# A change to a kernel

A Trainium2 kernel in raw Bass. Each change is traced through the code before it is run; then its result is given, and at the end why.

## The inputs

The reference program's inputs, by name, type and shape:

~~~text
L0_attn_x: float32 [8, 1024, 256]
L0_attn_Wq: float32 [256, 256]
L0_attn_Wk: float32 [256, 256]
L0_attn_Wv: float32 [256, 256]
L0_attn_Wo: float32 [256, 256]
L0_ffn_q_node_w: float32 [15, 256]
L0_ffn_q_node_b: float32 [15]
L0_ffn_q_w1: float32 [16, 256, 64]
L0_ffn_q_b1: float32 [16, 64]
L0_ffn_q_w2: float32 [16, 64, 256]
L0_ffn_q_b2: float32 [16, 256]
L0_ffn_k_node_w: float32 [15, 256]
L0_ffn_k_node_b: float32 [15]
L0_ffn_k_w1: float32 [16, 256, 64]
L0_ffn_k_b1: float32 [16, 64]
L0_ffn_k_w2: float32 [16, 64, 256]
L0_ffn_k_b2: float32 [16, 256]
L0_ffn_v_node_w: float32 [15, 256]
L0_ffn_v_node_b: float32 [15]
L0_ffn_v_w1: float32 [16, 256, 64]
L0_ffn_v_b1: float32 [16, 64]
L0_ffn_v_w2: float32 [16, 64, 256]
L0_ffn_v_b2: float32 [16, 256]
~~~

## The kernel

This version passes the check below. Parts that the changes do not touch are left out, as marked.

~~~python
from contextlib import ExitStack
import concourse.bass as bass
from concourse import mybir
from concourse.alu_op_type import AluOpType as ALU
ACT = mybir.ActivationFunctionType
F32 = mybir.dt.float32
F32R = mybir.dt.float32r
BF16 = mybir.dt.bfloat16
P = 128
LN_EPS = 1e-5
B, S, C = 8, 1024, 256
HEADS, DH = 16, 16
WIN = 64
HALO = WIN // 2
QT = S // P
NBLK = S // WIN
GH = 8
DV = DH + 1
# ... lines 19 to 22 left out
SPLIT_ROWS = 6 * DH
ROWS = SPLIT_ROWS + 3
NETS = 3
LEAVES, LEAF_W = 16, 64
# ... lines 27 to 29 left out
TILE = 256
# ... lines 31 to 40 left out
PAGE_MORE = 10
SETUP = 2
TRANSFERS = 20
# ... lines 44 to 58 stand in the diff
LAST_TREE, LAST_PLACE, LAST_SCATTER, EARLY_SCATTERS = 0, 7, 25, 6
MAX_AT = (18, 34, 50, 66)
# ... lines 61 to 71 stand in the diff
NODES_AT = (42, 58, 74, 90)
# ... lines 73 to 79 stand in the diff
        "T": 1 <= u < 2 * B,
        "q": 0 <= u + 1 < 2 * B, "k": 0 <= u + 1 < 2 * B, "d": 0 <= u + 1 < 2 * B,
        "X": b + 1 < B,
        "V": 0 <= b < B, "S": 0 <= b < B,
# ... lines 84 to 87 left out
def names_at(b, g):
    if (b, g) in LAST_JOBS:
        return LAST_JOBS[b, g][0]
    return JOBS[g] if b < B else []
# ... lines 92 to 95 left out
def before(kinds, b, g, j):
    n = 0
    for bb in range(-1, B + 2):
        for gg in (0, 1):
            for jj, name in enumerate(names_at(bb, gg)):
                if (bb, gg, jj) >= (b, g, j):
                    return n
                if name[0] in kinds and present(name, bb, gg):
                    n += 1
    return n
ALL_JOBS = "TqkXVSORK"
SPLIT_JOBS = "TqkXR"
def wait(eng, sem, value):
    if isinstance(value, int) and value <= 0:
        return
    eng.wait_ge(sem, value)
def alone(eng):
    eng.nop(nofuse=True)
# ... lines 114 to 119 left out
class Shared:
    def __init__(self, nc, ctx):
        def sb(name, shape, dt=F32):
            return ctx.enter_context(nc.sbuf_tensor(name, shape, dt))
        self.xs = [nc.dram_tensor(f"sorted_x{n}", (IN_ROWS, C), F32).ap() for n in range(NETS)]
        self.ident = sb("ident", [P, P])
# ... lines 126 to 133 left out
    def place_weights(self, slot0):
        def at(name, offset, shape, dt=F32):
# ... lines 136 to 139 left out
    def weight_transfer(self, eng, net, s, k, done):
        _, _, a1, c1, a2, c2 = net
        if k < 2:
            dst = self.w1[s][:, :, 2 + k, :].bitcast(F32)
            src = a1[:, P * k:P * k + P, :].rearrange("l p h -> p l h")
        elif k < 4:
            r = 32 * (k - 2)
            dst, src = self.w1[s][r:r + 1, :, 4, :].bitcast(F32), c1.unsqueeze(0)
        elif k < 12:
            half, ls = (k - 4) // 4, slice(4 * (k % 4), 4 * (k % 4) + 4)
            dst = self.w2[s][64 * half:64 * half + 64, 1, ls].bitcast(F32)
            src = a2[ls].rearrange("l h c -> h l c")
        else:
            ls = slice(2 * (k - 12), 2 * (k - 12) + 2)
            dst = self.b2[s][:, C * ls.start:C * ls.stop]
# ... lines 155 to 160 left out
def window_attention(nc, x, w_q, w_k, w_v, w_o, nets, x1, keep):
    with ExitStack() as ctx:
        def sb(name, shape, dt=F32):
            return ctx.enter_context(nc.sbuf_tensor(name, shape, dt))
        def psum(name, shape):
            return ctx.enter_context(nc.psum_tensor(name, shape, F32))
        def sem(name):
            return ctx.enter_context(nc.semaphore(name))
        ident, neg_half, y = keep.ident, keep.neg_half, keep.y
# ... lines 170 to 183 left out
        neg_one = sb("neg_one", [P, 1])
        ident_b = sb("ident_b", [P, P], BF16)
        outside = sb("outside", [P, WIN], BF16)
        pads = sb("pads", [P, 2], BF16)
        x_in = sb("x_in", [P, QT, C])
        xt_hi = sb("xt_hi", [P, 2, XPAD], F32R)
        xt_lo = sb("xt_lo", [P, 2, XPAD], F32R)
        k_diff = d_parts[:, 2:4, :].rearrange("p a s -> p (a s)").bitcast(F32)
        rest = sb("rest", [P, S // 2])
        row_max = [sb(f"row_max{g}", [P, STEPS]) for g in (0, 1)]
# ... lines 194 to 205 stand in the diff
        rt_hi = sb("rt_hi", [P, 2, 2 * P], F32R)
        rt_lo = sb("rt_lo", [P, 2, 2 * P], F32R)
        node_raw = above[0:NETS * NODE_PAD, 3, 0:C]
# ... lines 209 to 238 left out
        earlier = sb("earlier", [P, P], BF16)
# ... lines 240 to 243 left out
        rstd = sb("rstd", [P, QT])
        p_diff = [psum(f"p_diff{i}", [P, 512]) for i in range(2)]
# ... lines 246 to 251 stand in the diff
        p_job = psum("p_job", [P, 512])
        s_w = sem("weights_loaded")
        s_const = sem("constants_step")
        s_whi = sem("weights_hi")
        s_wlo = sem("weights_lo")
# ... lines 257 to 260 left out
        s_jdone = sem("job_results_out_of_the_bank")
# ... lines 262 to 274 left out
        s_stack = [sem(f"stack_loaded{h}") for h in range(GH)]
# ... lines 276 to 281 left out
        s_e1 = sem("first_exp")
        s_ww = sem("window_weights")
# ... lines 284 to 291 stand in the diff
        s_veps = sem("var_eps_ready")
        s_rstd = sem("rstd_ready")
# ... lines 294 to 393 left out
        def late(b, g, step, lag):
            for age in (1, 0):
                w = 2 * b + g - age
                for h in range(GH):
                    if 0 <= w < 2 * B and QT * h + lag == step + STEPS * age:
                        yield w, w % 2, h
# ... lines 400 to 406 left out
        def _(sp):
# ... lines 408 to 446 left out
            def clear(i, n, r):
                wait_alone(sp, s_nz, 6)
                rows = xs[n][TILE * i:TILE * i + TILE, :].rearrange("(p j) c -> p (j c)", p=P)
# ... lines 450 to 455 left out
            def load_stack(b, g, h):
# ... lines 457 to 462 left out
                rows = slice(h, P, GH)
                half = SPLIT_ROWS // 2
# ... lines 465 to 479 left out
        def _(pool):
            n = 0
            def const(ins):
                nonlocal n
                n += 1
                ins.then_inc(s_const, 1)
            const(nc.gpsimd.memset(ident[:], 0.0))
            const(nc.gpsimd.memset(outside[:], 0.0))
            pool.wait_ge(s_const, 2)
# ... lines 489 to 492 left out
            pool.wait_ge(s_const, 4)
# ... lines 494 to 499 left out
            pool.wait_ge(s_const, 9)
            const(nc.gpsimd.memset(k_stack[SPLIT_ROWS:ROWS, :, HALO:HALO + S], 1.0))
            pool.wait_ge(s_const, 10)
            const(nc.gpsimd.memset(v_tiles[:, :, :, DH:DV], 1.0))
            pool.wait_ge(s_const, 11)
            const(nc.gpsimd.memset(v_tiles[0:HALO, 0, :, DH:DV], 0.0))
            pool.wait_ge(s_const, 12)
            const(nc.gpsimd.memset(v_tiles[HALO:64, VT - 1, :, DH:DV], 0.0))
            pool.wait_ge(s_const, 13)
            const(nc.gpsimd.memset(pads[:], 0.0))
            pool.wait_ge(s_const, 14)
            const(nc.gpsimd.memset(pads[0:HALO, 0:1], OUTSIDE))
            const(nc.gpsimd.memset(pads[P - HALO:P, 1:2], OUTSIDE))
# ... lines 513 to 518 stand in the diff
            pool.wait_ge(s_const, CONSTANTS)
            nc.gpsimd.memset(node_raw, 0.0).then_inc(s_nz, 1)
            nc.gpsimd.memset(node_b[:], 0.0).then_inc(s_nz, 1)
# ... lines 522 to 527 left out
            def table(i):
                if i < LEAVES:
                    nc.gpsimd.memset(leaf_id[:, :, i:i + 1], float(i)).then_inc(s_leaf_id, 1)
            def unit(b, g):
                u = 2 * b + g
                for s in range(STEPS):
# ... lines 534 to 547 left out
                    for j, kind, i in jobs(b, g, s, 3):
                        if kind in PROJ:
# ... lines 550 to 553 left out
                            if kind == "d":
                                pool.wait_ge(s_drest, before("d", b, g, j) + 1)
                            else:
                                pool.wait_ge(s_jdone, before(ALL_JOBS, b, g, j) + 1)
                            alone(pool)
                            nc.gpsimd.tensor_copy(parts[:, 2, cols], rest[:]).then_inc(s_mid, 1)
                            pool.wait_ge(s_mid, k + 1)
                            nc.gpsimd.tensor_tensor(parts[:, low, cols], rest[:], parts[:, 2, cols],
# ... lines 562 to 581 stand in the diff
                    if r < last:
                        pool.wait_ge(s_jdone, before(ALL_JOBS, r + 2, 0, names_at(r + 2, 0).index("K0")) + 1)
                    else:
                        pool.wait_ge(s_jdone, jobs_done + 11)
# ... lines 586 to 592 left out
                if k == 1:
                    nc.gpsimd.tensor_scalar(over[:], over[:], 1.0 / TILE, 0.5 - 0.5 / TILE,
                                            ALU.mult, ALU.add).then_inc(s_page, 1)
                if k == 2:
                    nc.gpsimd.tensor_scalar(over[:], over[:], 0.0, whole, ALU.max, ALU.add).then_inc(s_page, 1)
                if k == 3:
                    nc.gpsimd.tensor_scalar(pages, wide[0], -whole, None, ALU.add).then_inc(s_page, 1)
                if 4 <= k < 8:
                    by, of, to = 1 << (k - 4), (0, 1, 2, 1)[k - 4], (1, 2, 1, 2)[k - 4]
                    nc.gpsimd.tensor_tensor(sums[:, to, :, AHEAD - 1:AHEAD - 1 + LEAVES],
                                            sums[:, of, :, AHEAD - 1:AHEAD - 1 + LEAVES],
                                            sums[:, of, :, AHEAD - 1 - by:AHEAD - 1 - by + LEAVES],
                                            ALU.add).then_inc(s_page, 1)
                if k == 8:
                    nc.gpsimd.tensor_scalar(wide[1], first, float(TILE), None, ALU.mult).then_inc(s_page, 1)
                if k == 9:
                    nc.gpsimd.tensor_tensor(more[:], fresh[:], start, ALU.subtract).then_inc(s_page, 1)
                if k == 10:
                    nc.gpsimd.tensor_tensor(sums[:, 0, :, AHEAD - 1], first[:, :, LEAVES - 1], pages[:, :, LEAVES - 1],
                                            ALU.add).then_inc(s_page, 1)
# ... lines 613 to 616 left out
                if k == 13:
                    nc.gpsimd.tensor_tensor(base, base, step_a[:], ALU.add).then_inc(s_page, 1)
                if k == 14:
                    nc.gpsimd.tensor_scalar(wide[2], pages, float(TILE), None, ALU.mult).then_inc(s_page, 1)
                if k == 15:
                    nc.gpsimd.tensor_tensor(cap, cap, step_a[:], ALU.add).then_inc(s_page, 1)
                if k == 16:
                    nc.gpsimd.tensor_tensor(count, count, got[:], ALU.add).then_inc(s_page, 1)
                if k == 17:
                    nc.gpsimd.tensor_tensor(room, cap, count, ALU.subtract).then_inc(s_page, 1)
                if k == 18:
                    nc.gpsimd.tensor_tensor(into, count, base, ALU.add).then_inc(s_page, 1)
                if k == 19:
                    nc.gpsimd.tensor_tensor(start, cap, base, ALU.add).then_inc(s_page, 1)
            def max_rows(w, i, k):
# ... lines 632 to 639 left out
                wait(pool, s_win, GH * (w - 1) + 2 * i + 2)
                alone(pool)
                for part in range(3):
                    row = SPLIT_ROWS + part
                    pool.dma_start(q_stack[row:row + 1, 2 * i:2 * i + 2, :],
                                   m_parts[:, part, :]).then_inc(s_mrow, 16)
            def values(b, g):
                pool.wait_ge(s_jdone, before(ALL_JOBS, b, 0, JOBS[0].index("V4")) + 1)
                wait(pool, s_pv, GH * (2 * b + g - 1))
                alone(pool)
                hs = slice(GH * g, GH * g + GH)
# ... lines 651 to 667 stand in the diff
                nc.gpsimd.tensor_scalar(var_eps[:], mean_var[:, :, 1], LN_EPS, None, ALU.add).then_inc(s_veps, 1)
                pool.wait_ge(s_veps, b + 1)
                nc.gpsimd.tensor_tensor(rstd[:], var_eps[:], neg_half[:], ALU.pow).then_inc(s_rstd, 1)
            def last_spread(h):
                qs = slice(QT // 2 * h, QT // 2 * h + QT // 2)
                pool.wait_ge(s_mv, QT * last + QT // 2 * (h + 1))
                alone(pool)
                nc.gpsimd.tensor_scalar(var_eps[:, qs], mean_var[:, qs, 1], LN_EPS, None, ALU.add).then_inc(s_veps, 1)
# ... lines 676 to 695 left out
        def _(pe):
            pe.wait_ge(s_const, 3)
# ... lines 698 to 701 left out
            def rank(part):
# ... lines 703 to 706 left out
                for t in range(4 * part, 4 * part + 4):
                    ins = nc.tensor.matmul(ranks[:, t + 1:QT + 1], all_ones[:],
                                           blocks[:, t:t + 1].to_broadcast([P, QT - t, NCOL]),
                                           start=False, stop=t == QT - 1, skip_group_check=True)
                return ins
            def job(b, g, j, kind, i, part):
                u = 2 * b + g
                if part == 0:
                    wait(pe, s_jdone, before(ALL_JOBS, b, g, j))
# ... lines 716 to 722 stand in the diff
                        pe.wait_ge(s_norm, QT * (b - 2 + g) + 2 * i + 2)
                    if kind == "K":
                        pe.wait_ge(s_tree, 1 + TREE * (b - 1))
                if kind == "T":
                    for q in (2 * part, 2 * part + 1):
                        ins = nc.tensor.transpose(p_job[:, P * q:P * q + P], att[:, 4 * i + q, :], ident[:])
# ... lines 729 to 734 left out
                if kind == "X":
                    c, half = i // 2, i % 2
# ... lines 737 to 764 left out
            def unit(b, g):
                cur = 0 <= b < B
                u = 2 * b + g
                if g == 1 and b == -1:
                    pe.wait_ge(s_wlo, 4)
                    pe.wait_ge(s_whi, 4)
                    pe.wait_ge(s_const, CONSTANTS)
# ... lines 772 to 779 left out
                for s in range(STEPS):
# ... lines 781 to 793 left out
                    for part in (0, 1, 2):
                        for j, kind, i in jobs(b, g, s, part):
                            if kind != "d" and (part < 2 or kind == "S"):
                                job(b, g, j, kind, i, part)
# ... lines 798 to 808 stand in the diff
                wait(pe, s_go, k)
                if r == B - 2:
                    four_node_scores(i, p_win).then_inc(s_rn, 1)
                    return
                for t in (0, 1):
                    cols = slice(P * t, P * t + P)
# ... lines 815 to 818 left out
            def four_node_scores(p, bank):
                for t in range(4):
                    cols = slice(HALO + P * (4 * p + t), HALO + P * (4 * p + t) + P)
                    for c in (0, 1):
                        ins = three(bank[:, NCOL * t:NCOL * t + NCOL], xt_hi[:, c, cols], xt_lo[:, c, cols],
                                    node_hi[:, c, :], node_lo[:, c, :], c == 0, c == 1)
# ... lines 825 to 831 stand in the diff
                    ins.then_inc(s_jmm, 1)
                pe.wait_ge(s_above, 2 * B * STEPS)
                pe.wait_ge(s_jdone, before(ALL_JOBS, B, 1, 0))
                for i in range(4):
                    pe.wait_ge(s_jdone, jobs_done + i // 2 + 1)
# ... lines 837 to 842 left out
                pe.wait_ge(s_e1, 2 * 2 * B * GH)
                pe.wait_ge(s_go, decisions_of(last - 1))
                for p in (0, 1):
# ... lines 846 to 853 left out
                    pe.wait_ge(s_jdone, jobs_done + 2 * p + 8)
                    four_node_scores(p, bank_n[p]).then_inc(s_rn, 1)
                pe.wait_ge(s_jdone, jobs_done + 6)
# ... lines 857 to 880 left out
            def window_scores(w, o, h, half):
# ... lines 882 to 884 left out
                wait(pe, s_e1, 2 * k + half)
# ... lines 886 to 892 left out
                nc.tensor.matmul(p_win[:, edge], ident_b[:], pads[:, half:half + 1].to_broadcast([P, WIN]),
                                 start=False, stop=False, skip_group_check=True)
                for n in range(NBLK // 2):
                    i = NBLK // 2 * half + n
                    ins = nc.tensor.matmul(p_win[:, WIN * n:WIN * n + WIN], k_stack[0:ROWS, h, WIN * i:WIN * i + P],
                                           q_stack[0:ROWS, h, WIN * i:WIN * i + WIN], start=False,
                                           stop=n == NBLK // 2 - 1, skip_group_check=True)
                if half == 1:
# ... lines 901 to 925 stand in the diff
            for n in range(NETS):
                ins = nc.tensor.transpose(p_job[0:1, TAB * n:TAB * n + TAB], page_leaf[0:TAB, n:n + 1],
                                          ident[0:TAB, 0:TAB])
            ins.then_inc(s_lt, 1)
        @block.scalar
        def _(act):
# ... lines 932 to 936 left out
            def job(b, g, j, kind, i):
                u = 2 * b + g
                if kind == "d":
                    act.wait_ge(s_kdiff, before("d", b, g, j) + 1)
                    nc.scalar.activation(d_parts[:, 0, :], k_diff, ACT.Copy).then_inc(s_dhi, 1)
                    return
                act.wait_ge(s_jmm, before(ALL_JOBS, b, g, j) + 1)
                if kind == "T":
                    nc.scalar.activation(at_hi[:, 1 - g, 512 * i:512 * i + 512], p_job[:], ACT.Copy).then_inc(s_jact, 1)
# ... lines 946 to 952 left out
                if kind == "X":
                    at = HALO + 512 * (i % 2)
                    nc.scalar.activation(xt_hi[:, i // 2, at:at + 512], p_job[:], ACT.Copy).then_inc(s_jact, 1)
# ... lines 956 to 964 left out
                if kind == "V":
# ... lines 966 to 969 left out
                    nc.scalar.activation(
                        v_tiles[:, 2 * i:2 * i + n, :, 0:DH],
                        p_job[:, 0:C * n].rearrange("p (t h d) -> p t h d", d=DH, h=HEADS),
                        ACT.Copy).then_inc(s_jdone, 1)
            def unit(b, g):
# ... lines 975 to 979 left out
                for s in range(STEPS):
# ... lines 981 to 992 left out
                    for half in (0, 1):
                        for w, o, h in late(b, g, s, EXP_LAGS[half]):
                            first_exponential(GH * w + h, h, half)
                    for w, o, h in late(b, g, s, EXP2_LAG):
                        second_exponential(GH * w + h, h)
            def first_exponential(k, h, half):
# ... lines 999 to 1009 stand in the diff
                    nc.scalar.activation(at_hi[:, 1, 512 * i:512 * i + 512], bank_t[i][:], ACT.Copy).then_inc(s_jact, 1)
                act.wait_ge(s_rn, decisions_of(last - 1))
# ... lines 1012 to 1018 left out
        def _(dve):
            nc.vector.memset(xt_hi[:, :, 0:HALO].bitcast(F32), 0.0)
# ... lines 1021 to 1027 stand in the diff
            for w in range(4):
                dve.wait_ge(s_whi, w + 1)
                for a in (0, 1):
# ... lines 1031 to 1036 stand in the diff
                    dve.wait_ge(s_dhi, before("d", b, g, j) + 1)
                    dve.wait_ge(s_parts, before(PROJ, b, g, j))
                    nc.vector.tensor_tensor(rest[:], k_diff, d_parts[:, 0, :], ALU.subtract).then_inc(s_drest, 1)
                elif kind in SPLIT_JOBS:
                    dve.wait_ge(s_jact, before(SPLIT_JOBS, b, g, j) + 1)
                else:
                    dve.wait_ge(s_jmm, before(ALL_JOBS, b, g, j) + 1)
                if kind == "T":
                    nc.vector.tensor_tensor(at_lo[:, 1 - g, 512 * i:512 * i + 512], p_job[:],
                                            at_hi[:, 1 - g, 512 * i:512 * i + 512].bitcast(F32),
                                            ALU.subtract).then_inc(s_jdone, 1)
                if kind == "R" and b == B - 1 and g == 1:
                    nc.vector.tensor_tensor(four(xt_lo, i), p_job[:].rearrange("p (c n) -> p c n", c=2),
                                            four(xt_hi, i).bitcast(F32), ALU.subtract).then_inc(s_jdone, 1)
                elif kind == "R":
                    nc.vector.tensor_tensor(rt_lo[:], p_job[:].rearrange("p (c n) -> p c n", c=2),
                                            rt_hi[:].bitcast(F32), ALU.subtract).then_inc(s_jdone, 1)
                if kind == "K":
                    wait(dve, s_parts, before(PROJ, b, g, j))
                    rows_of_ranks(b - 2).then_inc(s_jdone, 1)
                if kind == "X":
                    at = HALO + 512 * (i % 2)
                    nc.vector.tensor_tensor(xt_lo[:, i // 2, at:at + 512], p_job[:],
                                            xt_hi[:, i // 2, at:at + 512].bitcast(F32),
                                            ALU.subtract).then_inc(s_jdone, 1)
                if kind in "qk":
                    if kind == "k" and i == 0:
                        dve.wait_ge(s_kfirst, before("d", b, g, j) + 1)
                    wait(dve, s_parts, before(PROJ, b, g, j))
                    parts = {"q": q_parts, "k": k_parts}[kind]
                    nc.vector.tensor_tensor(rest[:], p_job[:], parts[:, int(kind == "q"), 512 * i:512 * i + 512],
                                            ALU.subtract).then_inc(s_jdone, 1)
# ... lines 1069 to 1077 stand in the diff
                    nc.vector.tensor_tensor(y[:, (b - 1) % 2, 2 * i:2 * i + 2].rearrange("p t c -> p (t c)"), p_job[:],
                                            y[:, (b - 1) % 2, 2 * i:2 * i + 2].rearrange("p t c -> p (t c)"),
                                            ALU.add).then_inc(s_jdone, 1)
            def rows_of_ranks(r):
                wait(dve, s_place, PLACE * r)
                wait(dve, s_page, PAGE * r)
                ranks = p_job[:, 0:QT * NCOL].rearrange("p (t k) -> p t k", k=NCOL)
                nc.vector.tensor_copy(got[:], p_job[:, QT * NCOL:(QT + 1) * NCOL]).then_inc(s_pick, 1)
                nc.vector.tensor_tensor(beyond.rearrange("p (t k) -> p t k", k=NCOL), ranks,
                                        room.unsqueeze(1).to_broadcast([P, QT, NCOL]), ALU.is_ge).then_inc(s_pick, 1)
                return nc.vector.tensor_tensor(row.rearrange("p (t n) l -> p t (n l)", n=NETS), ranks,
                                               into.unsqueeze(1).to_broadcast([P, QT, NCOL]), ALU.add)
            def number_pages():
                dve.wait_ge(s_nz, 5)
                nc.vector.tensor_reduce(page_no[:], earlier[:], mybir.AxisListType.X, ALU.add).then_inc(s_state, 1)
                dve.wait_ge(s_state, 3)
                nc.vector.tensor_scalar(page_no[:], page_no[:], -1.0, float(P - 1),
                                        ALU.mult, ALU.add).then_inc(s_state, 1)
# ... lines 1096 to 1147 left out
            def last_outputs(i):
                dve.wait_ge(s_jmm, jobs_done + i + 3)
                rows = y_last[:, 2 * i:2 * i + 2].rearrange("p t c -> p (t c)")
# ... lines 1151 to 1183 left out
            def place(r, k):
# ... lines 1185 to 1204 left out
                if k == 4:
                    nc.vector.tensor_reduce(slot_more[:], row, mybir.AxisListType.X, ALU.add).then_inc(s_place, 1)
                if k == 5:
                    nc.vector.tensor_tensor(slot_f[:], slot_f[:], slot_more[:], ALU.add).then_inc(s_place, 1)
                if k == 6:
# ... lines 1210 to 1212 left out
                    nc.vector.scalar_tensor_tensor(step_b[:].rearrange("p (n l) -> p n l", l=LEAVES), first,
                                                   page_no[:, 0:1], pages, ALU.subtract, ALU.add).then_inc(s_place, 1)
                if k == 7:
                    nc.vector.scalar_tensor_tensor(step_c[:].rearrange("p (n l) -> p n l", l=LEAVES), first,
                                                   page_no[:, 0:1], leaf_id[:], ALU.is_le, ALU.mult).then_inc(s_place, 1)
                if k == 8:
                    nc.vector.scalar_tensor_tensor(step_c[:], step_b[:], 0.0, step_c[:],
                                                   ALU.is_gt, ALU.mult).then_inc(s_place, 1)
                if k == 9:
                    nc.vector.tensor_tensor(owner, owner, step_c[:], ALU.add).then_inc(s_place, 1)
            def row_stats(b, g, j, q):
                dve.wait_ge(s_jdone, before(ALL_JOBS, b, g, j) + 1)
# ... lines 1225 to 1229 left out
            def normalise(b, q):
                dve.wait_ge(s_rstd, b + 1)
                nc.vector.tensor_scalar(y[:, b % 2, q], y[:, b % 2, q], mean_var[:, q, 0:1], rstd[:, q:q + 1],
                                        ALU.subtract, ALU.mult).then_inc(s_norm, 1)
            def unit(b, g):
                cur = 0 <= b < B
                u = 2 * b + g
                if u == 0:
                    nodes_low()
# ... lines 1239 to 1244 stand in the diff
                        dve.wait_ge(s_half, k + 1)
                        alone(dve)
                        nc.vector.tensor_tensor_reduce(
                            out=above[:, s % 4], in0=p_half[s % 3][:], in1=above[:, s % 4], scale=1.0, scalar=-3.0e38,
                            op0=ALU.add, op1=ALU.max, accum_out=row_max[g][:, s:s + 1]).then_inc(s_max, 1)
                    if g == 1 and 1 <= b < B and NORM_FIRST <= s < NORM_FIRST + QT:
                        normalise(b - 1, s - NORM_FIRST)
                    for w, i, k in maxima(b, g, s, 1):
                        dve.wait_ge(s_mhi, k + 1)
                        wait(dve, s_mparts, k)
                        nc.vector.scalar_tensor_tensor(m_rest[:], p_max, -1.0, m_parts[:, 0, :],
                                                       ALU.mult, ALU.subtract).then_inc(s_mrest, 1)
# ... lines 1257 to 1275 left out
                        for k in range(TREE - 1):
                            tree(b - 2, k)
# ... lines 1278 to 1307 stand in the diff
            nc.vector.tensor_reduce(page_leaf[:], owner.rearrange("p (n l) -> p n l", n=NETS),
                                    mybir.AxisListType.X, ALU.add).then_inc(s_owned, 1)
            dve.wait_ge(s_lt, 1)
            nc.vector.tensor_copy(tile_leaf[:].rearrange("o n t -> o (n t)"), p_job[0:1, 0:NETS * TAB])
# ... lines 1312 to 1323 left out
def leaf_attention(nc, x1, nets, out, keep):
    with ExitStack() as ctx:
        def sb(name, shape, dt=F32):
            return ctx.enter_context(nc.sbuf_tensor(name, shape, dt))
        def psum(name, shape):
            return ctx.enter_context(nc.psum_tensor(name, shape, F32))
        def sem(name):
            return ctx.enter_context(nc.semaphore(name))
# ... lines 1332 to 1339 left out
        def at(name, offset, shape, dt=F32):
# ... lines 1341 to 1355 left out
        ident = keep.ident
# ... lines 1357 to 1383 left out
        s_wlo = [sem(f"weights_lo{n}") for n in range(NETS)]
# ... lines 1385 to 1412 left out
        s_av = sem("weighted_values")
        s_inv = sem("inverse_mass")
# ... lines 1415 to 1464 left out
        def value_halves(g):
            b, k = g // QT, g % QT
            at = (5, 7) if b == 0 else (3, 5)
# ... lines 1468 to 1535 left out
        def _(pe):
# ... lines 1537 to 1621 left out
            def weighted_values(g):
                b = g // QT
                pe.wait_ge(s_plo, 2 * (g + 1))
                if g % QT == 0:
                    pe.wait_ge(s_vlo, 2 * (b + 1))
                wait(pe, s_y, g)
                for t in range(QT):
                    ins = three(p_out[:, 0:C], pt_hi[:, g % 2, t, :], pt_lo[:, g % 2, t, :],
                                val_hi[b % 2][:, t, :], val_lo[b % 2][:, t, :], t == 0, t == QT - 1)
                ins.then_inc(s_av, 1)
# ... lines 1632 to 1746 left out
        def _(dve):
# ... lines 1748 to 1766 left out
            def hidden(j):
                dve.wait_ge(s_hhi, j + 1)
                rows = slice(0, LEAF_W)
# ... lines 1770 to 1868 left out
~~~

## The check

Each version is built for the chip and then run in the instruction-level simulator with its race detector on. The run must end, and the outputs must be finite and agree with the reference within bounds. A version can fail by a data race, a semaphore race, a deadlock, NaN or inf, wrong values, a read of memory that it has not written, or a refusal by the build. The simulator fills memory that was never written with NaN and refuses most reads of bytes that still belong to an earlier tile.

## Change 1, to the kernel above

~~~diff
--- before.py
+++ after.py
@@ -44,15 +44,15 @@
 SLOT = 69632
 PIECES = 6
 JOBS = {
-    0: ["V0", "V1", "V2", "R3", "V3", "V4", "S0", "q0", "q1", "k0", "k1", "d0", "T0", "T1", "K0", "X0", "X1"],
-    1: ["O0", "O1", "O2", "O3", "X2", "X3", "R0", "q0", "q1", "k0", "k1", "d0", "T0", "T1", "R1", "R2"],
+    0: ["V0", "V1", "V2", "R3", "V3", "V4", "S0", "q0", "T0", "T1", "q1", "k0", "k1", "d0", "K0", "X0", "X1"],
+    1: ["O0", "O1", "O2", "O3", "X2", "X3", "R0", "q0", "T0", "T1", "q1", "k0", "k1", "d0", "R1", "R2"],
 }
 START = {
-    0: [0, 4, 8, 12, 16, 20, 24, 28, 32, 36, 40, 44, 45, 49, 53, 57, 61],
-    1: [0, 4, 8, 12, 16, 20, 24, 28, 32, 36, 40, 44, 45, 49, 53, 61],
+    0: [0, 4, 8, 12, 16, 20, 24, 28, 32, 36, 40, 44, 48, 52, 53, 57, 61],
+    1: [0, 4, 8, 12, 16, 20, 24, 28, 32, 36, 40, 44, 48, 52, 53, 61],
 }
 LAST_JOBS = {
-    (B - 1, 1): (["O0", "O1", "O2", "O3", "R0", "R1", "R2", "R3", "T0", "T1"], [0, 4, 8, 12, 29, 33, 37, 41, 45, 49]),
+    (B - 1, 1): (["O0", "O1", "O2", "O3", "R0", "R1", "T0", "T1", "R2", "R3"], [0, 4, 8, 12, 24, 28, 32, 36, 40, 44]),
     (B, 0): (["K0"], [4]),
 }
 LAST_NODES = (42, 58)
@@ -61,11 +61,12 @@
 PROJ = "qkd"
 WIN_LAGS = (29, 31)
 EXP_LAGS, EXP2_LAG = (30, 32), 33
-BASE_LAG = 34
-PV_LAGS = (34, 35, 36, 37)
-TOTAL_LAG, PAIR_LAG = 38, 39
+PV_LAG, TOTAL_LAG, TURN_LAG, ATT_LAG = 35, 36, 39, 39
 VALUES_AT = (24, 45)
-SUM_COPY_AT = 61
+GROUPS, GROUP_ROWS = 4, 32
+GROUP_BLOCKS = NBLK // GROUPS
+TURN_ROWS = GROUP_ROWS * (GROUPS - 1) + DV
+TURN_AT = 4
 OUTSIDE = -30000.0
 STATS_LAGS = 3, 4, 5
 SPREAD_AT, NORM_FIRST = 18, 20
@@ -73,7 +74,7 @@
 TREE_AT, PLACE_AT, SCATTER_AT, SCATTER_EVERY = 27, 56, 74, 4
 PLACE_STEPS = [0, 1, 2, 13, 14, 15, 17, 65, 66, 67]
 STACK_INC = 16 * 6
-CONSTANTS = 19
+CONSTANTS = 21
 def present(name, b, g):
     u = 2 * b + g
     return {
@@ -194,12 +195,16 @@
         m_parts = sb("m_parts", [2 * QT, 3, P], BF16)
         m_rest = sb("m_rest", [2 * QT, P])
         v_tiles = sb("v_tiles", [P, VT, HEADS, DV])
-        v_win = [sb(f"v_win{g}", [P, NBLK, GH, DV]) for g in (0, 1)]
-        v_sum = [sb("v_sum0", [P, HEADS, DV]), sb("v_sum1", [P, GH, DV])]
-        w_win = sb("w_win", [P, 2, S])
-        w_raw = w_win[:].rearrange("p n (a c) -> p n a c", c=C).rearrange("p n (m a) c -> p (n m) a c", a=2)
-        total = sb("total", [P, 2, 2 * QT, DV])
-        inv = sb("inv", [P, 2, 2 * QT])
+        v_flat = [sb(f"v_win{g}", [P, NBLK * GH * DV + GROUP_ROWS - DV]) for g in (0, 1)]
+        v_win = [v[:, 0:NBLK * GH * DV].rearrange("p (i h d) -> p i h d", h=GH, d=DV) for v in v_flat]
+        v_row = sb("v_row", [P, HEADS, DV])
+        v_total = sb("v_total", [P, 2, HEADS])
+        own_row = sb("own_row", [P, GROUP_ROWS])
+        w_win = sb("w_win", [P, 2, NBLK, WIN + 1])
+        w_raw = w_win[:].rearrange("p n i j -> p (n i j)")[:, 0:2 * S].rearrange("p (w a c) -> p w a c", a=2, c=C)
+        fixed = sb("fixed_values", [P, 2, GROUP_BLOCKS])
+        total = sb("total", [P, 2, GROUP_BLOCKS * WIN])
+        inv = sb("inv", [P, 2, GROUPS])
         att = sb("att", [P, QT, P])
         at_hi = sb("at_hi", [P, 2, S], F32R)
         at_lo = sb("at_lo", [P, 2, S], F32R)
@@ -246,6 +251,8 @@
         p_half = [psum(f"p_half{i}", [P, 512]) for i in range(3)]
         p_win = psum("p_win", [P, 512])
         p_pv = psum("p_pv", [P, 512])
+        p_values = p_pv[:, 0:GROUP_BLOCKS * (WIN + 1)].rearrange("p (c j) -> p c j", j=WIN + 1)
+        p_turn = p_pv[:, 256:512].rearrange("p (n j e) -> p n j e", n=2, e=GROUP_ROWS)
         p_max = p_win[0:2 * QT, 384:512]
         p_node = p_win[:, 0:2 * NETS * NODE_PAD]
         p_raw = p_half[0][:, 0:2 * NETS * NODE_PAD]
@@ -284,8 +291,11 @@
         s_pv = sem("pv_done")
         s_tot = sem("totals")
         s_inv = sem("inverse")
-        s_att = sem("attention_pair")
-        s_vsum1 = sem("v_sum_copied")
+        s_att = sem("attention_head")
+        s_turn = sem("totals_turned")
+        s_base = sem("values_outside_the_windows")
+        s_own = sem("own_row_step")
+        s_vtot = sem("value_totals")
         s_vwin = [sem(f"v_win_loaded{g}") for g in (0, 1)]
         s_stats = sem("stats_ready")
         s_mv = sem("mean_var_ready")
@@ -513,6 +523,8 @@
             pool.wait_ge(s_const, 16)
             const(nc.gpsimd.memset(neg_one[:], -1.0))
             const(nc.gpsimd.tensor_copy(ident_b[:], ident[:]))
+            for v in v_flat:
+                const(nc.gpsimd.memset(v[:, NBLK * GH * DV:], 0.0))
             assert n == CONSTANTS - 1
             pool.wait_ge(s_const, CONSTANTS - 1)
             nc.gpsimd.memset(v_tiles[64:P, VT - 1, :, DH:DV], 0.0).then_inc(s_const, 1)
@@ -562,20 +574,12 @@
                                                     ALU.subtract).then_inc(s_parts, 1)
                             copy, of = (0, 1) if kind == "q" else (3, 2)
                             nc.gpsimd.tensor_copy(parts[:, copy, cols], parts[:, of, cols]).then_inc(s_twice, 1)
-                    for w, o, h in late(b, g, s, PAIR_LAG):
-                        if h % 2:
-                            pair(b, g, w, h // 2)
                     for r, n, t in scatters(b, g, s):
                         pool.wait_ge(s_slot, r + 1)
                         pool.wait_ge(s_clear[r], 16 * (pages_by(r) - (pages_by(r - 1) if r else 0)))
                         keep.scatter(pool, r, n, t, s_scat[r % 2])
                     for r, k in paging(b, g, s):
                         new_pages(r, k)
-                    if s == SUM_COPY_AT and g == 0 and 0 <= b < B:
-                        pool.wait_ge(s_jdone, before(ALL_JOBS, b, 0, JOBS[0].index("S0")) + 1)
-                        wait(pool, s_tot, 2 * GH * b)
-                        alone(pool)
-                        nc.gpsimd.tensor_copy(v_sum[1][:], v_sum[0][:, GH:HEADS, :]).then_inc(s_vsum1, 1)
             def new_pages(r, k):
                 if k == 0:
                     pool.wait_ge(s_state, 2)
@@ -651,17 +655,6 @@
                 pool.dma_start(v_win[g][:, 0::2], v_tiles[:, 0:VT - 1, hs]).then_inc(s_vwin[g], 16)
                 pool.dma_start(v_win[g][0:64, 1::2], v_tiles[64:P, 0:VT - 1, hs]).then_inc(s_vwin[g], 16)
                 pool.dma_start(v_win[g][64:P, 1::2], v_tiles[0:64, 1:VT, hs]).then_inc(s_vwin[g], 16)
-            def pair(b, g, w, p):
-                k = 4 * w + p
-                pool.wait_ge(s_inv, k + 1)
-                if p == 0:
-                    wait(pool, s_jdone, before(ALL_JOBS, w // 2, w % 2, names_at(w // 2, w % 2).index("T1") + 1))
-                t = total[:, p % 2].rearrange("p (a q) d -> p a q d", a=2)
-                r = inv[:, p % 2].rearrange("p (a q) -> p a q", a=2).unsqueeze(3).to_broadcast([P, 2, QT, DH])
-                dst = att[:, :, 32 * p:32 * p + 32].rearrange("p q (a d) -> p a q d", a=2)
-                for a in (0, 1):
-                    ins = nc.gpsimd.tensor_tensor(dst[:, a], t[:, a, :, 0:DH], r[:, a], ALU.mult)
-                ins.then_inc(s_att, 1)
             def spread(b):
                 pool.wait_ge(s_mv, QT * (b + 1))
                 alone(pool)
@@ -716,7 +709,7 @@
                     if j and names_at(b, g)[j - 1] == "k1":
                         wait(pe, s_kdiff, before("k", b, g, j) // 2)
                     if kind == "T":
-                        pe.wait_ge(s_att, 4 * u)
+                        pe.wait_ge(s_att, GH * u)
                     if kind == "X":
                         pe.wait_ge(s_x, 16 * (b + 2))
                     if kind == "R":
@@ -798,11 +791,10 @@
                     for half in (0, 1):
                         for w, o, hh in late(b, g, s, WIN_LAGS[half]):
                             window_scores(w, o, hh, half)
-                    for w, o, hh in late(b, g, s, BASE_LAG):
-                        minus_blocks(w, o, hh)
-                    for part in range(len(PV_LAGS)):
-                        for w, o, hh in late(b, g, s, PV_LAGS[part]):
-                            weighted_values(w, o, hh, part)
+                    for w, o, hh in late(b, g, s, TURN_LAG):
+                        turn(GH * w + hh)
+                    for w, o, hh in late(b, g, s, PV_LAG):
+                        weighted_values(w, o, hh)
             def node_scores(r, i, k):
                 pe.wait_ge(s_jdone, before(ALL_JOBS, *route_job(r, i)) + 1)
                 wait(pe, s_e1, 2 * heads_before(nodes_start(r, i)))
@@ -825,7 +817,7 @@
                 return ins
             def last_batch():
                 pe.wait_ge(s_max, 2 * B * STEPS)
-                pe.wait_ge(s_att, 4 * 2 * B)
+                pe.wait_ge(s_att, GH * 2 * B)
                 for i in (0, 1):
                     for q in range(4):
                         ins = nc.tensor.transpose(bank_t[i][:, P * q:P * q + P], att[:, 4 * i + q, :], ident[:])
@@ -901,25 +893,28 @@
                     ins.then_inc(s_win, 1)
                 else:
                     ins.then_inc(s_win0, 1)
-            def minus_blocks(w, o, h):
+            def weighted_values(w, o, h):
+                k = GH * w + h
                 if h == 0:
                     pe.wait_ge(s_vwin[o], 24 * (w - o) + 48)
-                wait(pe, s_tot, GH * w + h)
-                nc.tensor.matmul(p_pv[:, 0:2 * QT * DV].rearrange("p (i d) -> p i d", d=DV),
-                                 neg_one[:].to_broadcast([P, P]), v_win[o][:, :, h, :], start=True, stop=False,
-                                 skip_group_check=True)
-            def weighted_values(w, o, h, part):
-                k = GH * w + h
-                if part == 0:
-                    pe.wait_ge(s_ww, k + 1)
-                n = QT // len(PV_LAGS)
-                for t in range(n * part, n * part + n):
-                    ins = nc.tensor.matmul(p_pv[:, 2 * DV * t:2 * DV * t + 2 * DV].rearrange("p (n d) -> p n d", n=2),
-                                           w_win[:, h % 2, P * t:P * t + P],
-                                           v_win[o][:, 2 * t:2 * t + 2, h, :], start=False, stop=t == QT - 1,
-                                           skip_group_check=True)
-                if part == len(PV_LAGS) - 1:
-                    ins.then_inc(s_pv, 1)
+                pe.wait_ge(s_ww, k + 1)
+                wait(pe, s_tot, k)
+                for c in range(GROUP_BLOCKS):
+                    for j in range(GROUPS):
+                        i = GROUP_BLOCKS * j + c
+                        at = DV * (GH * i + h)
+                        ins = nc.tensor.matmul(p_values[GROUP_ROWS * j:GROUP_ROWS * j + GROUP_ROWS, c, :],
+                                               v_flat[o][:, at:at + GROUP_ROWS], w_win[:, h % 2, i, :],
+                                               start=True, stop=True, skip_group_check=True)
+                ins.then_inc(s_pv, 1)
+            def turn(k):
+                pe.wait_ge(s_tot, k + 1)
+                wait(pe, s_att, k)
+                for n in (0, 1):
+                    at = 256 + P * n + TURN_AT
+                    ins = nc.tensor.transpose(p_pv[:, at:at + TURN_ROWS], total[0:TURN_ROWS, k % 2, P * n:P * n + P],
+                                              ident[0:TURN_ROWS, 0:TURN_ROWS])
+                ins.then_inc(s_turn, 1)
             batches(unit)
             last_batch()
             pe.wait_ge(s_owned, 1)
@@ -999,11 +994,15 @@
                 act.wait_ge(s_win if half else s_win0, k + 1)
                 if half == 0:
                     wait(act, s_pv, k - 1)
-                nc.scalar.activation(w_win[:, h % 2, 512 * half:512 * half + 512], p_win[:], ACT.Exp,
+                if k == 0:
+                    act.wait_ge(s_own, 1)
+                nc.scalar.activation(w_win[:, h % 2, NBLK // 2 * half:NBLK // 2 * half + NBLK // 2, 0:WIN],
+                                     p_win[:].rearrange("p (i j) -> p i j", j=WIN), ACT.Exp,
                                      scale=DH ** -0.5).then_inc(s_e1, 1)
             def second_exponential(k, h):
                 act.wait_ge(s_e1, 2 * k + 2)
-                nc.scalar.activation(w_win[:, h % 2], w_win[:, h % 2], ACT.Exp).then_inc(s_ww, 1)
+                weights = w_win[:, h % 2, :, 0:WIN]
+                nc.scalar.activation(weights, weights, ACT.Exp).then_inc(s_ww, 1)
             def last_batch():
                 for i in (0, 1):
                     act.wait_ge(s_jmm, jobs_done + i + 1)
@@ -1021,7 +1020,6 @@
             nc.vector.memset(xt_hi[:, :, HALO + S:XPAD].bitcast(F32), 0.0)
             nc.vector.memset(xt_lo[:, :, 0:HALO].bitcast(F32), 0.0)
             nc.vector.memset(xt_lo[:, :, HALO + S:XPAD].bitcast(F32), 0.0)
-            nc.vector.memset(v_sum[0][:, :, DH:DV], float(S))
             nc.vector.memset(sel[:, QT * NETS:, :], 0.0).then_inc(s_tree, 1)
             nc.vector.memset(state[:], 0.0).then_inc(s_state, 1)
             nc.vector.memset(sums[:], 0.0).then_inc(s_state, 1)
@@ -1031,6 +1029,14 @@
                     ins = nc.vector.tensor_tensor(columns(w_lo[:, w, a], w), by_head(w_raw[:, w, a]),
                                                   columns(w_hi[:, w, a], w).bitcast(F32), ALU.subtract)
                 ins.then_inc(s_wlo, 1)
+            dve.wait_ge(s_wlo, 4)
+            nc.vector.memset(w_win[:, :, :, WIN:WIN + 1], -1.0).then_inc(s_own, 1)
+            dve.wait_ge(s_const, 3)
+            nc.vector.tensor_reduce(own_row[:], ident[:].rearrange("p (j e) -> p e j", e=GROUP_ROWS),
+                                    mybir.AxisListType.X, ALU.add).then_inc(s_own, 1)
+            dve.wait_ge(s_own, 2)
+            nc.vector.tensor_scalar(v_row[:, :, DH], own_row[:, DH:DV].to_broadcast([P, HEADS]), float(S), None,
+                                    ALU.mult).then_inc(s_own, 1)
             def job(b, g, j, kind, i):
                 u = 2 * b + g
                 if kind == "d":
@@ -1069,9 +1075,15 @@
                     if kind == "k" and i == 1:
                         nc.vector.tensor_tensor(k_diff, k_diff, p_job[:], ALU.subtract).then_inc(s_kdiff, 1)
                 if kind == "S":
-                    wait(dve, s_vsum1, b)
-                    nc.vector.tensor_copy(v_sum[0][:, :, 0:DH],
-                                          p_job[:, 0:C].rearrange("p (h d) -> p h d", d=DH)).then_inc(s_jdone, 1)
+                    wait(dve, s_vtot, b)
+                    nc.vector.tensor_tensor(v_row[:, :, 0:DH], p_job[:, 0:C].rearrange("p (h d) -> p h d", d=DH),
+                                            own_row[:, 0:DH].unsqueeze(1).to_broadcast([P, HEADS, DH]),
+                                            ALU.mult).then_inc(s_jdone, 1)
+                    dve.wait_ge(s_own, 3)
+                    dve.wait_ge(s_jdone, before(ALL_JOBS, b, g, j) + 1)
+                    wait(dve, s_tot, GH * (2 * b - 2))
+                    nc.vector.tensor_reduce(v_total[:, b % 2], v_row[:], mybir.AxisListType.X,
+                                            ALU.add).then_inc(s_vtot, 1)
                 if kind == "O":
                     if i == 0:
                         dve.wait_ge(s_xres, 16 * b)
@@ -1239,6 +1251,10 @@
                     number_pages()
                 for s in range(STEPS):
                     h, q = s // QT, s % QT
+                    for w, o, hh in late(b, g, s, ATT_LAG):
+                        inverse(GH * w + hh)
+                    for w, o, hh in late(b, g, s, TOTAL_LAG):
+                        outside_values(w, o, hh)
                     if cur:
                         k = STEPS * u + s
                         dve.wait_ge(s_above, k + 1)
@@ -1278,30 +1294,38 @@
                     for r, k in placing(b, g, s):
                         place(r, k)
                     for w, o, hh in late(b, g, s, TOTAL_LAG):
-                        totals(b, w, o, hh)
-                    for w, o, hh in late(b, g, s, PAIR_LAG):
-                        if hh % 2:
-                            k = GH * w + hh
-                            dve.wait_ge(s_tot, k + 1)
-                            nc.vector.reciprocal(inv[:, hh // 2 % 2],
-                                                 total[:, hh // 2 % 2, :, DH]).then_inc(s_inv, 1)
-            def totals(b, w, o, h):
+                        totals(w, o, hh)
+                    for w, o, hh in late(b, g, s, ATT_LAG):
+                        attention(w, hh)
+            def outside_values(w, o, h):
                 k = GH * w + h
+                if h == 0:
+                    dve.wait_ge(s_vtot, w // 2 + 1)
                 dve.wait_ge(s_pv, k + 1)
-                if h % 2 == 0:
-                    wait(dve, s_att, 4 * w + h // 2 - 1)
-                if h == 0 and o == 0:
-                    dve.wait_ge(s_jdone, before(ALL_JOBS, w // 2, 0, JOBS[0].index("S0")) + 1)
-                if h == 0 and o == 1:
-                    dve.wait_ge(s_vsum1, w // 2 + 1)
-                bank = p_pv[:, 0:2 * QT * DV].rearrange("p (q n d) -> p q n d", n=2, d=DV)
-                for n in (0, 1):
-                    rows = slice(64 * n, 64 * n + 64)
-                    ins = nc.vector.tensor_tensor(total[rows, h // 2 % 2, QT * (h % 2):QT * (h % 2) + QT, :],
-                                                  bank[rows, :, n, :],
-                                                  v_sum[o][rows, h, :].unsqueeze(1).to_broadcast([64, QT, DV]),
-                                                  ALU.add)
-                ins.then_inc(s_tot, 1)
+                wait(dve, s_tot, k - 1)
+                nc.vector.tensor_scalar(fixed[:, k % 2], p_values[:, :, WIN],
+                                        v_total[:, w // 2 % 2, GH * o + h:GH * o + h + 1], None,
+                                        ALU.add).then_inc(s_base, 1)
+            def totals(w, o, h):
+                k = GH * w + h
+                dve.wait_ge(s_base, k + 1)
+                wait(dve, s_turn, k - 1)
+                nc.vector.tensor_tensor(total[:, k % 2].rearrange("p (c j) -> p c j", j=WIN), p_values[:, :, 0:WIN],
+                                        fixed[:, k % 2].unsqueeze(2).to_broadcast([P, GROUP_BLOCKS, WIN]),
+                                        ALU.add).then_inc(s_tot, 1)
+            def inverse(k):
+                dve.wait_ge(s_turn, k + 1)
+                wait(dve, s_att, k)
+                nc.vector.reciprocal(inv[:], p_turn[:, :, :, TURN_AT + DH]).then_inc(s_inv, 1)
+            def attention(w, h):
+                k = GH * w + h
+                dve.wait_ge(s_inv, k + 1)
+                if h == 0:
+                    wait(dve, s_jdone, before(ALL_JOBS, w // 2, w % 2, names_at(w // 2, w % 2).index("T1") + 1))
+                nc.vector.tensor_tensor(att[:, :, DH * h:DH * h + DH].rearrange("p (j n) d -> p n j d", n=2),
+                                        p_turn[:, :, :, TURN_AT:TURN_AT + DH],
+                                        inv[:].unsqueeze(3).to_broadcast([P, 2, GROUPS, DH]),
+                                        ALU.mult).then_inc(s_att, 1)
             batches(unit)
             last_batch()
             dve.wait_ge(s_place, PLACE * B)
~~~

### Trace

1. Diff in order.
- `JOBS`, `START`, `LAST_JOBS`: T0/T1 move to steps 32 and 36; q1, k0, k1, d0 move to 40..52.
- Lags: values 35, totals 36, turn and attention 39. `CONSTANTS` is 21.
- Buffers: `v_flat`, `v_row`, `v_total`, `own_row`, padded `w_win`, `fixed`, `total`, `inv`.
- PSUM: `p_values` and `p_turn` both lie in bank `p_pv`.
- Semaphores: `s_turn`, `s_base`, `s_own`, `s_vtot` come in, `s_vsum1` goes, and `s_att` now counts heads.
- Pool: two memsets in, `pair` and the sum copy out.
- PE: `weighted_values` and `turn`. ACT: strided exponentials. DVE: setup, job S, `outside_values`, `totals`, `inverse`, `attention`.

2. Job tables. List 0 has 17 names and 17 starts; list 1 has 16 and 16. T0 at 32 waits `s_att, GH * u`. Head 7 of the previous window has lag 39, so 56+39=95, which is step 31 of unit u. T1 starts at 36 and `attention` for head 0 sits at the end of step 39, behind its `T1` wait. In the last list R1 at 28 needs normalise of row 3, step 23. Both waits are met by earlier DVE work.

3. Could K0 deadlock behind d0? Its DVE copy waits `s_parts` through d0, whose Pool part is now at about step 55. Pool's d0 needs only `s_drest` and earlier work, and K0 does not start before 53. The paging schedule is unprinted, so no hang is shown.

4. Constants and setup. Two more `const` calls take n from 18 to 20, as the assert requires. The `s_own` steps are 1 for the -1 memset, 2 for `own_row`, 3 for `v_row`. The memset follows `s_wlo` 4, so `w_raw` (2048 of 2080 elements) has been consumed. ACT waits `s_own` 1 at k=0, so values(0) sees the column through `s_ww`. `own_row` is 1 where p%32 equals e.

5. SBUF bytes per partition. `v_flat` +120, `v_sum` to `v_row` -544, `v_total` +128, `own_row` +128, `w_win` +128, `total` -128, `fixed` +32, `inv` -96: net -232. Space shrinks.

6. Bounds of `v_flat`. The largest `at` is 17*(8*15+7)=2159, plus 32 is 2191, exactly the width 2176+15. The last 15 columns are zeroed on `s_const`, which PE waits to `CONSTANTS`. Rows 17..31 elsewhere hold the next head, loaded under `s_vwin`.

7. Do the two PSUM views share bytes? `p_values` takes 4*65=260 columns, 0..259. `p_turn` starts at 256, but `turn` writes 260..372 and 388..500, and DVE reads from `TURN_AT`=4 in each group. No byte is shared, although the bank is.

8. Values. Column 64 gives minus the block sum; adding `v_total` gives the sum outside the window. Row 32j+e, column 64c+q becomes partition 64(c%2)+q, column 32j+e after the turn. The token is 256j+128n+p, so the tile is 2j+n, as `(j n)` says. Denominator row 16 holds S on rows p%32==16. The arithmetic agrees with the removed code.

9. Operand rules. Matmul outputs start at partitions 0, 32, 64, 96 with 32 rows; row tiles are all K=128. `attention` has one PSUM input and three free dimensions, which the three 3-D patterns hold. Each `start=True` is a complete matmul, so cleared bits lose no partial sum.

10. Buffer reuse. `total[k % 2]` is guarded by `wait(dve, s_turn, k - 1)`, `fixed` by `s_tot` k-1, `inv` by `s_att` k, `p_turn` bytes by PE's `wait(pe, s_att, k)`. `v_total[b % 2]` is guarded by `s_tot` GH*(2b-2). `w_win` keeps `s_pv` k-1.

11. What orders DVE's reads of `p_turn` for head k against PE's next write of that bank? The reads are `nc.vector.reciprocal(inv[:], p_turn[...])` and the `attention` multiply. PE's next write is `weighted_values` for k+1, which, apart from `s_vwin` at a window's head 0, waits only `s_ww` k+2 and `s_tot` k+1. `s_tot` k+1 comes from `totals(k)`, before the turn of k. `s_ww` comes from ACT, which waits neither `s_inv` nor `s_att`. The Trainium skill's PSUM page says a TensorE write and a VectorE read collide on one bank and quadrant even at disjoint columns, so the byte separation of step 7 does not help.

12. Middle trip. With `cur` true, values(k+1) runs at step 8h+43. Three `p_half` banks rotate and DVE reads each one, so writing step 43's bank should require the `s_max` of step 40, issued after `attention` in step 39. The PE wait is unprinted, but bank reuse demands it. In steady state this indirect chain orders the two.

13. Last trips, window 15. Unit (B,0) has `cur` false, so no DVE maximum remains. Values for heads 4..7 fall at steps 3, 11, 19, 27; turns for heads 4..7 at 7, 15, 23, 31. Head 4: PE issues window scores for head 5 half 1 and turn(124) in step 7, then in step 11 writes values(125). Needed are `s_tot` 125, already set before the turn, and `s_ww` 126, from ACT. DVE in step 7 does `inverse(124)` and, at the end of the step, `attention(124)`; K0 starts at 4, and its copy falls in step 6. No printed line makes PE wait for `s_att` 125 until `turn(125)`, after the write. K0's PE wait at step 4 precedes all this.

14. Does the exponential time separate them? ACT's half and second exponentials take well over a microsecond after the scores, near the length of the turn plus the DVE operations, and DVE may also hold routing work in between. Elapsed time is no ordering, and the margin is small.

15. Weighing. Deadlock, layout, space and build rules close on printed lines. The one open place is bank `p_pv`: `attention(k)` on DVE against `weighted_values(k+1)` on PE in the final unit, where the maxima's indirect ordering is gone. The forecast is a PSUM bank conflict reported as a race; the doubt is whether an unprinted wait orders the tail, or whether the conflict is judged only by actual overlap.

Verdict before the run: it fails with a data race (chance of passing: 44 in 100).

### Result

The version failed with a data race.

~~~text
PsumBankConflict: PSUM bank conflict (core 0): PE WRITE(p_pv) and the earlier DVE READ(p_pv) both use PSUM bank 6, partitions 0-31, and nothing orders them: the earlier instruction is DVE instruction #3185 and engine PE is only synchronized with DVE instructions through #3184.
Prior Instruction I-29454 : DVE TensorTensor wait:S[inverse]>=124 out=[dt.float32@att_set+48:[[1024, 128], [128, 2], [256, 4], [1, 16]]] in=[dt.float32@p_pv_set+260:[[512, 128], [32, 8], [1, 16]], dt.float32@inv_set:[[8, 128], [1, 8], [0, 16]]] op=AluOpType.mult  update:S[attention_head]++1
Current Instruction I-17311 :  PE Matmult wait:S[totals]>=124 out=[dt.float32@p_pv_set:[[512, 32], [1, 65]]] in=[dt.float32@w_win_set:[[2080, 128], [1, 65]], dt.float32@v_win1_set+68:[[2191, 128], [1, 32]]] start_tensor_calc=True stop_tensor_calc=True tile_size=(128, 32) tile_position=(0, 0) 
~~~

## Trying a fix

Step 11 found it: `attention(123)`, waiting for `S[inverse]>=124`, reads bank 6, and nothing orders `weighted_values(124)`, whose Matmult waits for `S[totals]>=124`. That is one head before step 13's example. PE needs `s_att` k before its values write; `turn` waits too late.

~~~diff
--- before.py
+++ after.py
@@ -900,4 +900,5 @@
                 pe.wait_ge(s_ww, k + 1)
                 wait(pe, s_tot, k)
+                wait(pe, s_att, k)
                 for c in range(GROUP_BLOCKS):
                     for j in range(GROUPS):
~~~

Each PE write of `p_pv` now follows DVE's reads: values wait for the previous attention, the turn waits for its totals. The new wait points four steps back, from 8h+35 to 8h+31, and the turn it needs is issued earlier on PE, so no cycle shows. No space or count changes. The run stopped near the last heads, so the final batch could still hide a fault; a pass is likely. Chance of passing: 88 in 100.

The patched version passed the check.

The pass confirms that the added order clears the reported conflict and brings no deadlock in the simulator; the patched version was not run on a chip. The patch cures the fault. It gives up only PE writing head k's values into `p_pv` while DVE still finishes head k-1's attention, an overlap that the bank does not allow. The `s_tot` wait beside it and the `s_att` wait in `turn` are now implied. The check asked for no other change.

## Why change 1 failed

In the kernel before the change `s_tot` was a sufficient release of the bank: `totals` was the last DVE reader of `p_pv`, and `pair` read only SBUF. The rule comes from the message and from the Trainium skill's PSUM page: a TensorE write and a VectorE read at once in one bank and quadrant collide. A chip is exposed whenever the two overlap.

The trace in hindsight. Step 11 decided it: it named the two `p_turn` readers, the next writer, and why `s_tot` k+1 and `s_ww` do not order them.

Step 13 walked a later trip than the one reported. It lists the head 4 write in step 3 among its values but does not test it against head 3's attention in step 63 of the unit before.

Step 12 rests on an unprinted PE wait for `p_half` reuse; the message shows that the ordering is absent at the tail. Step 3 rests on an unprinted paging schedule, so step 15 overstates when it says that deadlock closes on printed lines; the pass of the patched version shows that none occurs in the simulator. The first result settles both doubts of step 15 for this pair: nothing orders it, and the checker objects to missing order.

To carry over. When a change puts a second result into a PSUM bank already in use, find the last access that another engine makes to the same bank and quadrants, and check that the next write is ordered after it, by a wait of its own or through a chain of other waits. Test the last trips too, where other work may no longer supply the order.
